# A change to a kernel

A Trainium2 kernel in raw Bass. Each change is traced through the code before it is run; then its result is given, and at the end why.

## The inputs

From the reference program:

~~~python
kernel_name = 'mk_flamingo_gated_d2_seqx_r8_6c0351'
~~~

The reference program's inputs, by name, type and shape:

~~~text
x: float32 [8, 128, 128]
ctx_1024: float32 [8, 128, 128]
mask_BxS2_bf1: bool [8, 128]
g_xattn: float32 [2]
g_ffn: float32 [2]
L0_xattn_W_reduce: float32 [128, 128]
L0_xattn_b_reduce: float32 [128]
L0_ffn_gate_w: float32 [2, 128]
L0_ffn_w1: float32 [2, 128, 512]
L0_ffn_b1: float32 [2, 512]
L0_ffn_w2: float32 [2, 512, 128]
L0_ffn_b2: float32 [2, 128]
L0_ffn_sw1: float32 [128, 512]
L0_ffn_sb1: float32 [512]
L0_ffn_sw2: float32 [512, 128]
L0_ffn_sb2: float32 [128]
L1_xattn_ln1_s: float32 [128]
L1_xattn_ln1_b: float32 [128]
L1_xattn_lnc_s: float32 [128]
L1_xattn_lnc_b: float32 [128]
L1_xattn_Wq: float32 [128, 1024]
L1_xattn_Wkv: float32 [128, 2048]
L1_xattn_null_kv: float32 [2, 64]
L1_xattn_Wo: float32 [1024, 128]
L1_xattn_lno_s: float32 [128]
L1_xattn_lno_b: float32 [128]
L1_ffn_gate_w: float32 [16, 128]
L1_ffn_gate_b: float32 [16]
L1_ffn_We1: float32 [16, 128, 64]
L1_ffn_be1: float32 [16, 64]
L1_ffn_We2: float32 [16, 64, 128]
L1_ffn_be2: float32 [16, 128]
L1_ffn_We3: float32 [16, 128, 64]
L1_ffn_be3: float32 [16, 64]
L1_ffn_ws1: float32 [128, 128]
L1_ffn_bs1: float32 [128]
L1_ffn_ws2: float32 [128, 128]
L1_ffn_bs2: float32 [128]
L1_ffn_ws3: float32 [128, 128]
L1_ffn_bs3: float32 [128]
~~~

## The kernel

This version passes the check below. Parts that the changes do not touch are left out, as marked.

~~~python
import concourse.bass as bass
from concourse import mybir
from contextlib import ExitStack
P = 128
B = 8
GB = 4
NG = B // GB
N = GB * P
HEADS = 16
PAIRS = HEADS // 2
WINDOW = 20
FC = 4
EXPERTS = 16
EC = 8
STEPS = NG * PAIRS * GB // 2
LAG = 3
NEG_BIG = -100000000.0
MASKED = -1e30
PAD = -2e38
LOW = -1e38
TAKEN = -3e38
EPS0, EPS1 = 1e-5, 1e-6
# ... lines 23 to 29 stand in the diff
    fp32, fp32r, bf16, u8 = mybir.dt.float32, mybir.dt.float32r, mybir.dt.bfloat16, mybir.dt.uint8
    ALU = mybir.AluOpType
    ACT = mybir.ActivationFunctionType
    AX = mybir.AxisListType
    with ExitStack() as stack:
        def sb(name, shape, dt=fp32):
            return stack.enter_context(nc.sbuf_tensor(name, shape, dt))
        def both(name, shape):
            with nc.sbuf_tensor(name + "_raw", shape, fp32) as plain:
                pass
            return plain, sb(name, shape, fp32r)
        def sem(name):
            return stack.enter_context(nc.semaphore(name))
        xr = sb("xr", [P, B, P])
        ctx = sb("ctx", [P, B, P])
        ctxT = sb("ctxT", [P, B * P])
        wredT = sb("wredT", [P, P])
        cols = sb("cols", [P, NCOLS])
        rows = sb("rows", [P, NROWS])
        gw = sb("gw", [P, EXPERTS])
        be2 = sb("be2", [EXPERTS, P])
        mask8 = sb("mask8", [1, B * P], u8)
        late_raw, late = both("late", [P, 2 * (EC + 1), P])
        wqT, wvT = late_raw[:, 0:8, :], late_raw[:, 8:16, :]
        shared, shared_r = both("shared", [P, 10 * N])
        wkblk, woblk = (shared[:, k * 4 * N:(k + 1) * 4 * N].rearrange("p (c r n) -> p c r n", c=8, r=2)
                        for k in range(2))
        part = [shared[:, k * N:(k + 1) * N] for k in range(10)]
        ident = sb("ident", [P, P])
        band = sb("band", [P, P])
        mhalf = sb("mhalf", [P, GB])
        warm = sb("warm", [P, GB])
        selr = sb("selr", [64, EC * P], fp32r)
        ones = sb("ones", [1, P], bf16)
        maskb = sb("maskb", [1, B * P], bf16)
# ... lines 65 to 71 left out
        Graw, G1 = both("G1", [P, HEADS, P])
        G = [sb("G0", [P, HEADS, P], fp32r), G1]
        wnull = [sb(f"wnull{k}", [P, HEADS], fp32r) for k in range(2)]
# ... lines 75 to 83 left out
        Wvo_raw, Wvo1 = (t[:, 0:4 * N].rearrange("p (h n) -> p h n", h=HEADS) for t in (shared, shared_r))
        Wvo = [sb("Wvo", [P, HEADS, P], fp32r), Wvo1]
# ... lines 86 to 90 left out
        wnf = sb("wnf", [P, HEADS])
# ... lines 92 to 144 left out
        pmn = sb("pmn", [P, 16, 2])
        t1 = sb("t1", [P, 16])
        t2 = sb("t2", [P, 16])
        t3 = sb("t3", [P, 16])
        gsp = sb("gsp", [P, GB, 12])
        gsr = sb("gsr", [P, GB, 12])
        top8 = sb("top8", [P, GB, 8])
        want = sb("want", [P, GB, 8])
        keep = sb("keep", [P, GB, 4])
        pen = sb("pen", [P, GB, 4])
        skp = sb("skp", [P, GB, EXPERTS])
        msp = sb("msp", [P, GB, 24])
        msr = sb("msr", [P, GB, 24])
        comb = [sb(f"comb{g}", [P, GB, EXPERTS]) for g in range(NG)]
        cTf = [sb(f"cTf{g}", [EXPERTS, N]) for g in range(NG)]
        cTs = [sb(f"cTs{g}", [64, N], fp32r) for g in range(NG)]
        sa, su, graw = free[0:2], free[2:4], part[4:7]
        gT = uT + [[shared_r[:, k * N:(k + 1) * N] for k in range(2)]]
        bank = [stack.enter_context(nc.psum_tensor(f"bank{k}", [P, N], fp32)) for k in range(8)]
        ld = {n: sem("ld_" + n) for n in
              ["x0", "x1", "ctx", "ctxT", "wredT", "cols", "rows", "w1", "w2", "wqk", "wvo", "moe", "small"]}
        consts = sem("consts")
        late_consts = sem("late_consts")
        prep = sem("prep")
        tanh_done = sem("tanh_done")
        var_ready = sem("var_ready")
        rstd_ready = sem("rstd_ready")
        dch = sem("dve_chain")
        xh_ready = sem("xh_ready")
        kr_full, kr_sb = sem("kr_full"), sem("kr_sb")
        xT_full, xT_sb = sem("xT_full"), sem("xT_sb")
        s0_full, sm_ready = sem("s0_full"), sem("sm_ready")
        p0_ready = sem("p0_ready")
        pT0_full, pT0_sb = sem("pT0_full"), sem("pT0_sb")
        o0_full, x1_ready = sem("o0_full"), sem("x1_ready")
# ... lines 180 to 186 stand in the diff
        cn_hi, cn_lo = sem("cn_hi"), sem("cn_lo")
        fT_hi, xn_raw, xn_hi = sem("fT_hi"), sem("xn_raw"), sem("xn_hi")
        pT_hi, x3_hi, x3T_sb = sem("pT_hi"), sem("x3_hi"), sem("x3T_sb")
        fm_ready = sem("fm_ready")
        fT_full, fT_sb = sem("fT_full"), sem("fT_sb")
        up_full, h_raw, h_hi = sem("up_full"), sem("h_raw"), sem("h_hi")
        h_hi_dve = sem("h_hi_dve")
        h_lo = [sem("h_lo_even"), sem("h_lo_odd")]
        dn_done = sem("dn_done")
        accT_sb, acc_full, x2_ready = sem("accT_sb"), sem("acc_full"), sem("x2_ready")
        cn_raw, cn_ready = sem("cn_raw"), sem("cn_ready")
        cnT_full, cnT_sb = sem("cnT_full"), sem("cnT_sb")
        x2T_full, xnT_sb = sem("x2T_full"), sem("xnT_sb")
        misc_full, misc_read = sem("misc_full"), sem("misc_read")
        t_full, t_sb = sem("t_full"), sem("t_sb")
        s_full, nm_ready, exp_done = sem("s_full"), sem("nm_ready"), sem("exp_done")
        d0_ready, pz_ready, p0n_ready = sem("d0_ready"), sem("pz_ready"), sem("p0n_ready")
        rr_ready, pn_ready = sem("rr_ready"), sem("pn_ready")
        pT_full, pT_sb = sem("pT_full"), sem("pT_sb")
        u_full, u_hi, u_sb = sem("u_full"), sem("u_hi"), sem("u_sb")
        out_done, o_full, o_read = sem("out_done"), sem("o_full"), sem("o_read")
        oT_full, oT_sb = sem("oT_full"), sem("oT_sb")
        xb_ready, x3_ready = sem("xb_ready"), sem("x3_ready")
        ex_ready, comb_ready = sem("ex_ready"), sem("comb_ready")
        chi_ready, c_ready = sem("chi_ready"), sem("c_ready")
        h1_full, h3_full, cb_full = sem("h1_full"), sem("h3_full"), sem("cb_full")
        silu_done, su_done, g_raw = sem("silu_done"), sem("su_done"), sem("g_raw")
        g_lo_dve = sem("g_lo_dve")
        g_hi, g_lo, dn1_done = sem("g_hi"), sem("g_lo"), sem("dn1_done")
        yT_sb, y_full = sem("yT_sb"), sem("y_full")
        x4_ready, stored = sem("x4_ready"), sem("stored")
        NCONST = 7
        LN0, LN1, LN2, LNX = 0, 2, 4, 6
        GRP = [slice(g * GB, (g + 1) * GB) for g in range(NG)]
        def bc(ap, n):
# ... lines 222 to 230 left out
        def wait_gated(engine, m):
            engine.wait_ge(g_lo, min(m + 1, LAST))
            if m >= LAST:
                engine.wait_ge(g_lo_dve, m + 1 - LAST)
# ... lines 235 to 238 left out
        def by_head(t, s):
            g, hp, bp = step(s)
            first = g * GB + 2 * bp
            return t[:, first:first + 2, 2 * hp:2 * hp + 2].rearrange("p b h -> p h b")
# ... lines 243 to 246 left out
        def _(sp):
# ... lines 248 to 254 left out
            for r in range(2):
                half = slice(64 * r, 64 * r + 64)
# ... lines 257 to 261 left out
            for r in range(2):
                half = slice(64 * r, 64 * r + 64)
# ... lines 264 to 279 left out
        def _(pool):
# ... lines 281 to 287 left out
            def power():
                nonlocal n_ln
                n_ln += 1
                pool.wait_ge(var_ready, n_ln)
                k = (n_ln - 1) % 2
                pool.tensor_tensor(rstd[:, k, :], ve[:, k, :], mhalf[:, :], op=ALU.pow).then_inc(rstd_ready, 1)
            put(pool.memset(mhalf[:, :], -0.5))
# ... lines 295 to 299 left out
                                   base=WINDOW, pattern=[[-1, P]], channel_multiplier=1), True)
            put(pool.affine_select(out=band[:, :], in_=band[:, :], compare_op=ALU.is_ge, fill=NEG_BIG,
                                   base=WINDOW, pattern=[[1, P]], channel_multiplier=-1))
            put(pool.memset(rs0[:, :, :], 0.0))
            assert done[consts] == NCONST
            power()
            power()
            pool.memset(shared[:, 4 * N:8 * N], 0.0).then_inc(blk_clear2, 1)
            put(pool.memset(nvblk[:, :, :], 0.0), False, late_consts)
            put(pool.memset(nkblk[:, :], 0.0), False, late_consts)
            put(pool.memset(selr[:, :].bitcast(fp32), 0.0), True, late_consts)
            for half in range(2):
                put(pool.affine_select(out=selr[:, :].rearrange("k (c r m) -> k c r m", c=EC, r=2),
                                       in_=selr[:, :].bitcast(fp32).rearrange("k (c r m) -> k c r m", c=EC, r=2),
                                       compare_op=ALU.not_equal, fill=1.0, base=-32 * half,
                                       pattern=[[-2, EC], [-1, 2], [0, 64]], channel_multiplier=1),
                    True, late_consts)
            put(pool.memset(ones[:, :], 1.0), False, late_consts)
            put(pool.memset(gsp[:, :, :], PAD), False, late_consts)
            put(pool.memset(msp[:, :, :], PAD), False, late_consts)
            put(pool.memset(want[:, :, :], PAD), False, late_consts)
            for g in range(NG):
                put(pool.memset(cTs[g][:, :].bitcast(fp32), 0.0), False, late_consts)
            def context_affine(g):
                pool.wait_ge(cn_raw, g + 1)
                pool.tensor_tensor(cn[:, GRP[g], :], cn[:, GRP[g], :], rep(rows[:, R_LNCS:R_LNCS + P], GB),
                                   op=ALU.mult).then_inc(cn_ready, 1)
                pool.wait_ge(cn_ready, 2 * g + 1)
                pool.tensor_tensor(cn[:, GRP[g], :], cn[:, GRP[g], :], rep(rows[:, R_LNCB:R_LNCB + P], GB),
                                   op=ALU.add).then_inc(cn_ready, 1)
            power()
            power()
            context_affine(0)
            power()
            def low(pair, whole, chunks, event):
# ... lines 335 to 343 stand in the diff
                if n == 0:
                    pool.wait_ge(w2_hi, 1)
                    low(w2s, w2raw, slice(8, 12), (w2_lo, 1))
            def hidden_low(u):
                pool.wait_ge(h_hi_dve, u // 2 + 1)
                pool.tensor_tensor(hT[u % 3][1], hraw[u % 4], hT[u % 3][0].bitcast(fp32),
                                   op=ALU.subtract).then_inc(h_lo[1], 1)
            def context_low(g):
                pool.wait_ge(cn_hi, g + 1)
                pool.tensor_tensor(cns[1][:, GRP[g], :], cn[:, GRP[g], :],
                                   cns[0][:, GRP[g], :].bitcast(fp32), op=ALU.subtract).then_inc(cn_lo, 1)
            def attention_input(g):
                pool.wait_ge(x2_ready, g + 1)
                pool.wait_ge(prep, 10)
                pool.tensor_tensor(xb[g][:, :, :], xr[:, GRP[g], :], rep(bt[:, :], GB),
                                   op=ALU.add).then_inc(xb_ready, 1)
            def normalise(s):
                pool.wait_ge(rr_ready, s + 1)
                pool.tensor_tensor(pr[s % 3][:, :, :], pr[s % 3][:, :, :], bc(rr[:, s % 2, :], P),
                                   op=ALU.mult).then_inc(pn_ready, 1)
            def output_gain(g):
                pool.wait_ge(o_read, g + 1)
                pool.tensor_tensor(z[g][:, :, :], z[g][:, :, :], rep(st[:, :], GB),
                                   op=ALU.mult).then_inc(xb_ready, 1)
            def output_add(g):
                pool.wait_ge(xb_ready, NG + g + 1)
                pool.tensor_tensor(xr[:, GRP[g], :], z[g][:, :, :], xb[g][:, :, :],
                                   op=ALU.add).then_inc(x3_ready, 1)
            for u in range(1, 24, 2):
                if u == 1:
                    power()
                if u == 17:
                    power()
                hidden_low(u)
                if u in (3, 7):
# ... lines 379 to 402 stand in the diff
                                   op=ALU.subtract).then_inc(d0_ready, 1)
            def null_prob(s):
                pool.tensor_tensor(by_head(p0n, s), two(pz[:, s % 2, :]), two(rr[:, s % 2, :]),
                                   op=ALU.mult).then_inc(p0n_ready, 1)
            for k in range(STEPS + 1):
                if k:
                    normalise(k - 1)
                    null_prob(k - 1)
# ... lines 411 to 417 stand in the diff
                if k in (21, 24):
                    power()
                if k == 22:
                    output_gain(0)
                if k == 23:
                    output_add(0)
                if 8 <= k < 17:
                    m, third = divmod(k - 8, 3)
                    pool.wait_ge(we_hi, k - 7)
                    low((we1s, we3s, we2s)[m], (we1raw, we3raw, we2raw)[m], slice(3 * third, 3 * third + 3), (we_lo, 1))
            def gated_low(m):
# ... lines 429 to 436 stand in the diff
            power()
            for m in range(2, LAST):
                gated_low(m)
        @block.tensor
        def _(pe):
            def product(dst, a, b, start=True, stop=True):
                pe.matmul(dst, a[0], b[0], start=start, stop=False, skip_group_check=True)
                pe.matmul(dst, a[0], b[1], start=False, stop=False, skip_group_check=True)
                return pe.matmul(dst, a[1], b[0], start=False, stop=stop, skip_group_check=True)
            def turn_back(k, event):
                for b in range(GB):
                    mm = pe.transpose(bank[k][:, b * P:(b + 1) * P], accT[:, b * P:(b + 1) * P], ident[:, :])
                mm.then_inc(event, 1)
            def window_keys(g):
                pe.matmul(bank[g][:, :], wredT[:, :], ctxT[:, g * N:(g + 1) * N],
                          start=True, stop=True).then_inc(kr_full, 1)
            def window_rows(g):
                pe.wait_ge(xh_ready, LN0 + g + 1)
                for b in range(GB):
                    mm = pe.transpose(bank[2 + g][:, b * P:(b + 1) * P], xh[g][:, b, :], ident[:, :])
                mm.then_inc(xT_full, 1)
            def window_scores(g):
                pe.wait_ge(kr_sb, g + 1)
                pe.wait_ge(xT_sb, g + 1)
                for b in range(GB):
                    mm = pe.matmul(bank[4 + g][:, b * P:(b + 1) * P], xT[g][:, b * P:(b + 1) * P],
                                   krT[g][:, b * P:(b + 1) * P], start=True, stop=True)
                mm.then_inc(s0_full, 1)
            def window_turn(g):
                pe.wait_ge(p0_ready, GB * (g + 1))
                for b in range(GB):
                    mm = pe.transpose(bank[g][:, b * P:(b + 1) * P], p0[g][:, b, :], ident[:, :])
                mm.then_inc(pT0_full, 1)
            def window_values(g):
                pe.wait_ge(pT0_sb, g + 1)
# ... lines 472 to 568 left out
            def null_scores(g):
                misc(f"q0_{g}")
                pe.wait_ge(xnT_sb, g + 1)
                product(bank[5][0:HEADS, :], [w[:, :] for w in wnull], xnT[g]).then_inc(misc_full, 1)
            def fold_query(n):
# ... lines 574 to 576 left out
                product(bank[2][:, :], [w[:, n % 16, :] for w in G], xnT[n // 16]).then_inc(t_full, 1)
# ... lines 578 to 581 left out
            for u in range(24 + LAG):
# ... lines 583 to 601 left out
                if u == 24:
                    pe.wait_ge(gw_lo, 5)
# ... lines 604 to 613 left out
                mm.then_inc(misc_full, 1)
            def scores(s):
                g, hp, bp = step(s)
                if s >= 2:
                    pe.wait_ge(exp_done, 4 * (s - 1))
                first = (g * GB + 2 * bp) * P
                pe.matmul(bank[s % 2][:, :].rearrange("p (h n) -> p h n", h=2), ones[:, :],
                          rep(maskb[:, first:first + 2 * P], 2), start=True, stop=True)
                pe.wait_ge(t_sb, 2 * (s // 2) + 2)
                for i in range(4):
                    b = 2 * bp + i % 2
                    mm = pe.matmul(bank[s % 2][:, i * P:(i + 1) * P],
                                   tT[2 * (s // 2 % 2) + i // 2][:, b * P:(b + 1) * P],
                                   cnT[:, (g * GB + b) * P:(g * GB + b + 1) * P],
                                   start=False, stop=True, skip_group_check=True)
                mm.then_inc(s_full, 1)
            def turn_probs(s):
                pe.wait_ge(pn_ready, s + 1)
                if s:
                    pe.wait_ge(pT_sb, s)
                for i in range(4):
                    mm = pe.transpose(bank[3][:, i * P:(i + 1) * P], pr[s % 3][:, i, :], ident[:, :])
                mm.then_inc(pT_full, 1)
            def gather_context(s):
                g, hp, bp = step(s)
                pe.wait_ge(pT_sb, s + 1)
                if s:
                    pe.wait_ge(u_sb, s)
                for i in range(2):
                    def batch(t):
                        return t.rearrange("p (h b n) -> p h b n", h=2, b=2)[:, :, i, :]
                    mm = product(batch(bank[4][:, :]), [c[:, g * GB + 2 * bp + i, :] for c in cns],
                                 [batch(t) for t in pT[s % 2]])
                mm.then_inc(u_full, 1)
            def project(s):
# ... lines 649 to 655 stand in the diff
                                 start=(s % 16 == 0 and i == 0), stop=False)
                mm.then_inc(out_done, 1)
            def turn_null(g):
                misc(f"p0_{g}")
                pe.wait_ge(p0n_ready, 16 * g + 16)
                for b in range(GB):
                    mm = pe.transpose(bank[5][0:HEADS, b * P:(b + 1) * P], p0n[:, g * GB + b, :], ident[:, :])
                mm.then_inc(misc_full, 1)
            def add_null(g):
                pe.wait_ge(misc_read, MISC.index(f"p0_{g}") + 1)
                pe.matmul(bank[6 + g][:, :], nw[:, :], p0T, start=False, stop=True,
                          skip_group_check=True).then_inc(oT_full, 1)
            def turn_output(g):
                pe.wait_ge(oT_sb, g + 1)
                turn_back(6 + g, o_full)
            def moe_rows(g):
                misc(f"x3_{g}")
                pe.wait_ge(xh_ready, LNX + g + 1)
                for b in range(GB):
                    mm = pe.transpose(bank[5][:, b * P:(b + 1) * P], xh[g][:, b, :], ident[:, :])
                mm.then_inc(misc_full, 1)
            def moe_logits(g):
                misc(f"lg_{g}")
                for b in range(GB):
                    mm = product(bank[5][:, b * EXPERTS:(b + 1) * EXPERTS],
                                 [t[:, b * P:(b + 1) * P] for t in x3T[g]], [w[:, :] for w in gws])
                mm.then_inc(misc_full, 1)
            def moe_weights(g):
                misc(f"cT_{g}")
                pe.wait_ge(comb_ready, g + 1)
                for b in range(GB):
                    mm = pe.transpose(bank[5][0:EXPERTS, b * P:(b + 1) * P], comb[g][:, b, :], ident[:, :])
                mm.then_inc(misc_full, 1)
            def moe_up(m):
                g, n = divmod(m, 9)
# ... lines 691 to 723 left out
            for k in range(STEPS + 4):
# ... lines 725 to 730 left out
                if k >= 4:
                    project(k - 4)
                if k + 3 < STEPS:
                    fold_query(k + 3)
                if k == 2:
                    mlp_turn(1)
                if k == 7:
                    attention_rows(1)
                if k == 9:
                    null_scores(1)
                if k == 10:
                    turn_null_scores(1)
                if k == 32:
                    pe.wait_ge(we_lo, 9)
                    pe.wait_ge(exp_done, 4 * (STEPS - 1))
                    pe.wait_ge(t_sb, STEPS)
                    moe_up(0)
                if k == 34:
                    pe.wait_ge(exp_done, 4 * STEPS)
                    pe.wait_ge(pT_sb, STEPS)
                    moe_up(1)
                if 1 <= k <= STEPS:
                    turn_probs(k - 1)
                if k in (17, 33):
                    turn_null((k - 17) // 16)
                if k in (19, 35):
                    add_null((k - 19) // 16)
                if k == 20:
                    turn_output(0)
                if k == 26:
                    moe_rows(0)
                if k == 28:
                    moe_logits(0)
                if k == 34:
                    moe_weights(0)
# ... lines 766 to 775 stand in the diff
                    moe_down(m - 2)
                if m == 3:
                    moe_rows(1)
                if m == 5:
                    moe_logits(1)
                if m == 9:
                    moe_weights(1)
                if m in (4, 13):
                    moe_bias(m // 13)
                if m == 12:
                    moe_turn(0)
            moe_turn(1)
        @block.scalar
        def _(act):
            def copy(dst, src, **kw):
                return act.activation(dst, src, ACT.Copy, **kw)
            act.wait_ge(consts, 1)
            act.activation(warm[:, :], mhalf[:, :], ACT.Exp)
            act.wait_ge(ld["cols"], 16)
            for g in range(NG):
                act.wait_ge(kr_full, g + 1)
                act.activation(krT[g][:, :], bank[g][:, :], ACT.Identity, bias=col(C_BRED)).then_inc(kr_sb, 1)
            act.wait_ge(ld["rows"], 16)
            act.activation(tg[:, :], rows[:, R_G:R_G + 4], ACT.Tanh).then_inc(tanh_done, 1)
            for g in range(NG):
                act.wait_ge(xT_full, g + 1)
                copy(xT[g][:, :], bank[2 + g][:, :]).then_inc(xT_sb, 1)
            act.wait_ge(consts, NCONST)
            def window_exp(g):
                act.wait_ge(sm_ready, g + 1)
                for b in range(GB):
                    act.activation(p0[g][:, b, :], sm[g][:, b, :], ACT.Exp, bias=nm0[:, g, b:b + 1],
                                   accum_out=rs0[:, g, b:b + 1]).then_inc(p0_ready, 1)
            def window_probs(g):
                act.wait_ge(pT0_full, g + 1)
                copy(pT0[g][:, :], bank[g][:, :]).then_inc(pT0_sb, 1)
            def folded(n):
                act.wait_ge(gw_full, n + 1)
                whole, scale = (Graw, HEADS ** -0.5) if n < 4 else (Wvo_raw, 1.0)
                copy(whole[:, 4 * (n % 4):4 * (n % 4) + 4, :], b4(6 + n % 2), scale=scale).then_inc(gw_sb, 1)
            def high(pair, whole, chunks, event):
                copy(pair[0][:, chunks, :], whole[:, chunks, :]).then_inc(*event)
            def folded_high(n):
                w, whole = (G, Graw) if n < 4 else (Wvo, Wvo_raw)
                act.wait_ge(gw_sb, n + 1)
                high(w, whole, slice(4 * (n % 4), 4 * (n % 4) + 4), (gw_hi, 1))
# ... lines 822 to 831 left out
            def first_high(pair, whole, k, event):
                high(pair, whole, slice(4 * k, 4 * k + 4), event)
# ... lines 834 to 868 left out
            copy(wnf[:, :], bank[6][:, 0:HEADS], scale=HEADS ** -0.5)
            copy(nw[:, :], bank[6][0:HEADS, P:2 * P]).then_inc(gw_sb, 1)
            for u in range(24):
# ... lines 872 to 883 left out
                if u == 9:
                    act.wait_ge(gw_sb, 9)
                    copy(wnull[0][:, :], wnf[:, :]).then_inc(gw_hi, 1)
# ... lines 887 to 923 left out
            def output_copy(g):
                act.wait_ge(oT_full, g + 1)
                copy(accT[:, :], bank[6 + g][:, :]).then_inc(oT_sb, 1)
            def silu(m):
# ... lines 928 to 930 left out
                act.activation(sa[m % 2], bank[m % 2][:, :], ACT.Silu,
# ... lines 932 to 951 left out
            for k in range(STEPS + 3):
                if 2 <= k < STEPS + 2:
                    probs_high(k - 2)
                if k == 20:
                    output_copy(0)
                if k + 2 < STEPS:
                    t_copy(k + 2)
                if k == 8:
                    attention_rows(1)
                if k == 10:
                    null_copies(1)
                if k == 11:
                    null_score_copy(1)
                if k >= 3:
                    gathered_high(k - 3)
                if 8 <= k < 17:
                    m, third = divmod(k - 8, 3)
                    act.wait_ge(ld["moe"], 48)
                    high((we1s, we3s, we2s)[m], (we1raw, we3raw, we2raw)[m], slice(3 * third, 3 * third + 3), (we_hi, 1))
                if k == 0:
                    folded_high(7)
                if k == 1:
                    mlp_output(1)
                if k < STEPS:
                    act.wait_ge(nm_ready, k + 1)
                    if k >= 3:
                        act.wait_ge(pT_full, k - 2)
                    if k >= 2:
                        act.wait_ge(rr_ready, k - 1)
                    for i in range(4):
                        act.activation(pr[k % 3][:, i, :], bank[k % 2][:, i * P:(i + 1) * P], ACT.Exp,
                                       bias=nm[:, k % 2, i:i + 1],
                                       accum_out=rs[:, k % 2, i:i + 1]).then_inc(exp_done, 1)
                    act.wait_ge(d0_ready, k + 1)
                    if k >= 2:
                        act.wait_ge(p0n_ready, k - 1)
                    act.activation(pz[:, k % 2, :], d0[:, k % 2, :], ACT.Exp).then_inc(pz_ready, 1)
                if k == 26:
                    act.wait_ge(misc_full, misc_uses("x3_0"))
                    copy(x3T[0][0], bank[5][:, :]).then_inc(x3_hi, 1)
                if k == 28:
# ... lines 993 to 1003 stand in the diff
                if m > 1:
                    gated_high(m - 1)
                if m == 3:
                    act.wait_ge(misc_full, misc_uses("x3_1"))
                    copy(x3T[1][0], bank[5][:, :]).then_inc(x3_hi, 1)
                if m == 6:
                    act.wait_ge(misc_read, MISC.index("lg_1") + 1)
                    act.activation(ex[:, :, :], sh[:, :, :], ACT.Exp).then_inc(ex_ready, 1)
                if m == 9:
                    high_part(1)
                if m == 11:
                    moe_output(0)
            moe_output(1)
        @block.vector
        def _(dve):
            links = 0
            def link(ins):
                nonlocal links
                links += 1
                ins.then_inc(dch, 1)
                dve.wait_ge(dch, links)
            norms = [0, 0]
            def spread(src, scale, eps):
                for b in range(GB):
                    last = dve.bn_stats(stats[:, b, :], src(b))
                link(last)
                for b in range(GB):
                    last = dve.bn_aggr(mv[:, norms[0] % 2, b, :], stats[:, b, :])
                link(last)
                dve.tensor_scalar(ve[:, norms[0] % 2, :], mv[:, norms[0] % 2, :, 1], scale, eps, op0=ALU.mult,
                                  op1=ALU.add).then_inc(var_ready, 1)
                norms[0] += 1
            def scaled(src, dst, event):
                k = norms[1] % 2
                norms[1] += 1
                dve.wait_ge(rstd_ready, norms[1])
                for b in range(GB):
                    last = dve.tensor_scalar(dst(b), src(b), mv[:, k, b, 0:1], rstd[:, k, b:b + 1],
                                             op0=ALU.subtract, op1=ALU.mult)
                last.then_inc(*event)
            def norm(src, dst, event, scale, eps):
                spread(src, scale, eps)
                scaled(src, dst, event)
# ... lines 1047 to 1070 left out
            dve.tensor_tensor(gwd[:, :], rows[:, R_GW:R_GW + P], rows[:, R_GW + P:R_GW + 2 * P],
                              op=ALU.subtract).then_inc(prep, 1)
# ... lines 1073 to 1079 left out
            for r in range(2):
                half = slice(64 * r, 64 * r + 64)
# ... lines 1082 to 1096 left out
            def mlp_choice(g):
                scaled(rows_of(g), lambda b: xh[g][:, b, :], (xh_ready, 1))
                dve.wait_ge(xh_ready, LN1 + g + 1)
                link(dve.tensor_tensor(gtmp, xh[g][:, :, :], rep(gwd[:, :], GB), op=ALU.mult))
                link(dve.tensor_reduce(gd[:, :], gtmp, axis=AX.X, op=ALU.add))
            def mlp_masks(g):
                link(dve.tensor_scalar(m0[:, :], gd[:, :], 0.0, None, op0=ALU.is_ge))
                link(dve.tensor_tensor(xm0[g][:, :, :], xh[g][:, :, :], bc(m0[:, :], P), op=ALU.mult))
                dve.tensor_tensor(xm1[g][:, :, :], xh[g][:, :, :], xm0[g][:, :, :],
                                  op=ALU.subtract).then_inc(fm_ready, 1)
            def rows_low(g, k):
                dve.wait_ge(fT_hi, 3 * g + k + 1)
                dve.tensor_tensor(fT[g][k][1], bank[k][:, :], fT[g][k][0].bitcast(fp32),
                                  op=ALU.subtract).then_inc(fT_sb, 1)
            window_out(0)
            dve.wait_ge(prep, 8)
            spread(rows_of(0), 1.0, EPS0)
            mlp_choice(0)
            rows_low(0, 0)
            mlp_masks(0)
            window_out(1)
            spread(rows_of(1), 1.0, EPS0)
            def hidden_low(u):
                dve.wait_ge(h_hi, u // 2 + 1)
                dve.tensor_tensor(hT[u % 3][1], hraw[u % 4], hT[u % 3][0].bitcast(fp32),
                                  op=ALU.subtract).then_inc(h_lo[0], 1)
            def mlp_output(g):
                dve.wait_ge(acc_full, g + 1)
                dve.scalar_tensor_tensor(xr[:, GRP[g], :], b4(6 + g), tg[:, 2:3], xr[:, GRP[g], :],
                                         op0=ALU.mult, op1=ALU.add).then_inc(x2_ready, 1)
                dve.wait_ge(x2_ready, g + 1)
                spread(rows_of(g), 1.0 + EPS1, EPS0 * EPS1)
            def attention_norm(g):
                scaled(rows_of(g), lambda b: xh[g][:, b, :], (xh_ready, 1))
            def attention_rows(g):
                dve.wait_ge(xn_hi, g + 1)
                dve.tensor_tensor(xnT[g][1], raw[g], xnT[g][0].bitcast(fp32), op=ALU.subtract).then_inc(xnT_sb, 1)
            def hidden_high(u):
                dve.wait_ge(h_raw, u + 1)
# ... lines 1136 to 1141 stand in the diff
                if u == 0:
                    rows_low(0, 1)
# ... lines 1144 to 1151 stand in the diff
                    dve.tensor_scalar(maskb[:, :], mask8[:, :], -1.0, -MASKED, op0=ALU.add,
                                      op1=ALU.mult).then_inc(prep, 1)
                if u == 8:
                    for k in range(3):
                        rows_low(1, k)
                if u == 14:
                    mlp_output(0)
                if u == 16:
                    attention_norm(0)
                if u == 20:
                    attention_rows(0)
            def shift(s):
                null = by_head(ns0, s)
                dve.wait_ge(s_full, s + 1)
                if s == 0:
                    dve.wait_ge(misc_read, MISC.index("s0_0") + 1)
                if s == 16:
                    dve.wait_ge(misc_read, MISC.index("s0_1") + 1)
                if s >= 2:
                    dve.wait_ge(exp_done, 4 * (s - 1))
                    dve.wait_ge(d0_ready, s - 1)
                link(dve.tensor_reduce(nmx[:, s % 2, :], b4(s % 2), axis=AX.X, op=ALU.max, negate=True))
                dve.tensor_tensor(two(nm[:, s % 2, :]), two(nmx[:, s % 2, :]), null, op=ALU.min).then_inc(nm_ready, 1)
            def sums(s):
                dve.wait_ge(pz_ready, s + 1)
                if s >= 2:
                    dve.wait_ge(p0n_ready, s - 1)
                link(dve.tensor_tensor(rt[:, :], rs[:, s % 2, :], pz[:, s % 2, :], op=ALU.add))
                dve.reciprocal(rr[:, s % 2, :], rt[:, :]).then_inc(rr_ready, 1)
            def probs_copy(s):
                dve.wait_ge(pT_hi, s + 1)
                dve.tensor_tensor(pT[s % 2][1], bank[3][:, :], pT[s % 2][0].bitcast(fp32),
                                  op=ALU.subtract).then_inc(pT_sb, 1)
            def gathered_low(s):
                dve.wait_ge(u_hi, s + 1)
                dve.tensor_tensor(uT[s % 2][1], bank[4][:, :], uT[s % 2][0].bitcast(fp32),
                                  op=ALU.subtract).then_inc(u_sb, 1)
# ... lines 1189 to 1211 left out
            def gate_start(g):
# ... lines 1213 to 1215 left out
                dve.tensor_tensor(sh[:, :, :], lg, bc(g4[:, :], EXPERTS), op=ALU.subtract).then_inc(misc_read, 1)
# ... lines 1217 to 1249 left out
            def low_part(g):
# ... lines 1251 to 1253 left out
                dve.tensor_tensor(cTs[g][32:32 + EXPERTS, :], cTf[g][:, :],
                                  cTs[g][0:EXPERTS, :].bitcast(fp32), op=ALU.subtract).then_inc(c_ready, 1)
            def gated(m):
                g, n = divmod(m, 9)
                dve.wait_ge(silu_done, m + 1)
                dve.wait_ge(h3_full, m + 1)
                if m >= 3:
                    wait_gated(dve, m - 3)
                dve.scalar_tensor_tensor(su[m % 2] if n else graw[m % 3], bank[2 + m % 2][:, :],
                                         col(C_BE3 + (n + 8) % 9), sa[m % 2], op0=ALU.add,
                                         op1=ALU.mult).then_inc(su_done, 1)
                if n:
                    dve.wait_ge(cb_full, 8 * g + n)
                    dve.wait_ge(su_done, m + 1)
                    dve.tensor_tensor(graw[m % 3], su[m % 2], bank[4][:, :], op=ALU.mult).then_inc(g_raw, 1)
            def gated_low(m):
                dve.wait_ge(g_hi, m + 1)
                dve.tensor_tensor(gT[m % 3][1], graw[m % 3], gT[m % 3][0].bitcast(fp32),
                                  op=ALU.subtract).then_inc(g_lo_dve, 1)
# ... lines 1273 to 1275 left out
                                         op0=ALU.mult, op1=ALU.add).then_inc(x4_ready, 1)
            def moe_rows(g):
                dve.wait_ge(x3_hi, g + 1)
                dve.tensor_tensor(x3T[g][1], bank[5][:, :], x3T[g][0].bitcast(fp32),
                                  op=ALU.subtract).then_inc(misc_read, 1)
            for k in range(STEPS + 4):
                if 1 <= k <= STEPS:
                    sums(k - 1)
                if k < STEPS:
                    shift(k)
                if 2 <= k < STEPS + 2:
                    probs_copy(k - 2)
                if 3 <= k < STEPS + 3:
                    gathered_low(k - 3)
                if k in (17, 33):
                    null_probs((k - 17) // 16)
                if k == 8:
                    attention_rows(1)
                if k == 21:
                    output_spread(0)
                if k == 22:
                    output_scaled(0)
                if k == 24:
                    moe_spread(0)
                if k == 25:
                    moe_scaled(0)
                if k == 27:
                    moe_rows(0)
                if k == 28:
                    gate_start(0)
                if k == 3:
                    mlp_output(1)
                if k == 4:
                    attention_norm(1)
                if 29 <= k < 34:
# ... lines 1311 to 1318 stand in the diff
                if m == 1:
                    moe_spread(1)
                if m == 2:
                    moe_scaled(1)
                if m == 4:
                    moe_rows(1)
                if m == 5:
                    gate_start(1)
                if m == 6:
                    gate_probs(1)
                    gate_pairs(1)
                if m == 7:
                    gate_groups(1)
                    gate_lower(1)
                if m == 8:
                    gate_experts(1)
                if m == 9:
                    low_part(1)
                if m == 12:
                    moe_output(0)
                if m > LAST:
                    gated_low(m - 1)
            gated_low(17)
            moe_output(1)
def kernel(x, ctx_1024, mask_BxS2_bf1, g_xattn, g_ffn, L0_xattn_W_reduce, L0_xattn_b_reduce,
           L0_ffn_gate_w, L0_ffn_w1, L0_ffn_b1, L0_ffn_w2, L0_ffn_b2, L0_ffn_sw1, L0_ffn_sb1,
           L0_ffn_sw2, L0_ffn_sb2, L1_xattn_ln1_s, L1_xattn_ln1_b, L1_xattn_lnc_s, L1_xattn_lnc_b,
           L1_xattn_Wq, L1_xattn_Wkv, L1_xattn_null_kv, L1_xattn_Wo, L1_xattn_lno_s,
           L1_xattn_lno_b, L1_ffn_gate_w, L1_ffn_gate_b, L1_ffn_We1, L1_ffn_be1, L1_ffn_We2,
           L1_ffn_be2, L1_ffn_We3, L1_ffn_be3, L1_ffn_ws1, L1_ffn_bs1, L1_ffn_ws2, L1_ffn_bs2,
           L1_ffn_ws3, L1_ffn_bs3):
    import numpy as np
    import concourse.bacc as bacc
    from concourse.bass_utils import run_bass_kernel_spmd
    A = np.asarray
# ... lines 1354 to 1401 left out
~~~

## The check

Each version is built for the chip and then run in the instruction-level simulator with its race detector on. The run must end, and the outputs must be finite and agree with the reference within bounds. A version can fail by a data race, a semaphore race, a deadlock, NaN or inf, wrong values, a read of memory that it has not written, or a refusal by the build. The simulator fills memory that was never written with NaN and refuses most reads of bytes that still belong to an earlier tile. The race detector takes semaphore waits and drains, with what follows from them, as order. Queue order serves between TensorE's matmuls and transposes, except in the row-tile case below; on another engine it does not order a compute instruction's write after an earlier compute instruction's read, whatever the distance. It also counts as data races, when nothing orders them, two engines on one PSUM bank and 32-partition quadrant, reads included; two matmuls from different row tiles of one tiling mode into one bank and quadrant; and two Pool instructions in which different Q7 cores both read or both write the same 16 partitions, the cores being counted from each operand's start partition. A wait on an engine's compute instruction covers its earlier compute instructions. Most reads of SBUF or PSUM bytes last written under another tensor's name are refused, padding included.

## Change 1, to the kernel above

~~~diff
--- before.py
+++ after.py
@@ -23,7 +23,7 @@
 C_BRED, C_B1, C_LN1S, C_LN1B, C_BE1, C_BE3, C_NK, C_NV, C_B2, C_BS2, NCOLS = (
     0, 1, 13, 14, 15, 24, 33, 34, 35, 38, 39)
 R_GW, R_LNCS, R_LNCB, R_LNOS, R_LNOB, R_GB, R_G, NROWS = 0, 256, 384, 512, 640, 768, 784, 788
-LAST = 16
+LAST = 14
 MISC = ["q0_0", "s0_0", "x2_1", "q0_1", "s0_1", "p0_0", "x3_0", "lg_0", "p0_1", "cT_0", "x3_1", "lg_1", "cT_1"]
 def gated_layers(nc, x, ctx_in, ctxT_in, wredT_in, cols_in, rows_in, w1_in, w2_in, wqT_in, wkT_in,
                  wvT_in, wo_in, gw_in, we1_in, we3_in, we2_in, be2_in, mask_in, out):
@@ -180,7 +180,7 @@
         blk_clear = sem("blk_clear")
         blk_clear2 = sem("blk_clear2")
         gw_full, gw_sb = sem("gw_full"), sem("gw_sb")
-        gw_hi, gw_lo = sem("gw_hi"), sem("gw_lo")
+        gw_hi, gw_lo, wvo_lo = sem("gw_hi"), sem("gw_lo"), sem("wvo_lo")
         w1_hi, w1_lo = sem("w1_hi"), sem("w1_lo")
         w2_hi, w2_lo = sem("w2_hi"), sem("w2_lo")
         we_hi, we_lo = sem("we_hi"), sem("we_lo")
@@ -335,9 +335,8 @@
                 pool.tensor_tensor(pair[1][:, chunks, :], whole[:, chunks, :],
                                    pair[0][:, chunks, :].bitcast(fp32), op=ALU.subtract).then_inc(*event)
             def folded_low(n):
-                pool.wait_ge(gw_hi, n + 1 + n // 4)
-                w, whole = (G, Graw) if n < 4 else (Wvo, Wvo_raw)
-                low(w, whole, slice(4 * (n % 4), 4 * (n % 4) + 4), (gw_lo, 1))
+                pool.wait_ge(gw_hi, n + 6)
+                low(Wvo, Wvo_raw, slice(4 * n, 4 * n + 4), (wvo_lo, 1))
             for n, k in enumerate((2, 0, 1)):
                 pool.wait_ge(w1_hi, n + 1)
                 low(w1s, w1raw, slice(4 * k, 4 * k + 4), (w1_lo, 1))
@@ -379,24 +378,14 @@
                     k = (u - 3) // 4
                     pool.wait_ge(w2_hi, 2 + k)
                     low(w2s, w2raw, slice(4 * k, 4 * k + 4), (w2_lo, 1))
-                if u == 1:
-                    folded_low(0)
                 if u == 5:
-                    folded_low(1)
                     context_affine(1)
-                if u == 9:
-                    folded_low(2)
-                    folded_low(3)
-                if u == 11:
-                    pool.wait_ge(gw_hi, 5)
-                    pool.tensor_tensor(wnull[1][:, :], wnf[:, :], wnull[0][:, :].bitcast(fp32),
-                                       op=ALU.subtract).then_inc(gw_lo, 1)
                 if u in (11, 13):
                     context_low((u - 11) // 2)
                 if u == 19:
                     attention_input(0)
                 if u in (15, 21, 23):
-                    folded_low({15: 4, 21: 5, 23: 6}[u])
+                    folded_low({15: 0, 21: 1, 23: 2}[u])
             def null_shift(s):
                 pool.wait_ge(nm_ready, s + 1)
                 pool.tensor_tensor(two(d0[:, s % 2, :]), two(nm[:, s % 2, :]), by_head(ns0, s),
@@ -411,7 +400,7 @@
                 if k < STEPS:
                     null_shift(k)
                 if k == 0:
-                    folded_low(7)
+                    folded_low(3)
                 if k == 4:
                     power()
                     attention_input(1)
@@ -429,8 +418,8 @@
                 pool.wait_ge(g_hi, m + 1)
                 pool.tensor_tensor(gT[m % 3][1], graw[m % 3], gT[m % 3][0].bitcast(fp32),
                                    op=ALU.subtract).then_inc(g_lo, 1)
+            power()
             gated_low(0)
-            power()
             output_gain(1)
             output_add(1)
             gated_low(1)
@@ -649,7 +638,7 @@
                 g, hp, bp = step(s)
                 pe.wait_ge(u_sb, s + 1)
                 if g == 0:
-                    pe.wait_ge(gw_lo, 6 + hp // 2)
+                    pe.wait_ge(wvo_lo, hp // 2 + 1)
                 for i in range(2):
                     mm = product(bank[6 + g][:, bp * 2 * P:(bp + 1) * 2 * P], [w[:, 2 * hp + i, :] for w in Wvo],
                                  [t[:, i * 2 * P:(i + 1) * 2 * P] for t in uT[s % 2]],
@@ -766,10 +755,10 @@
             for m in range(1, 20):
                 if 2 <= m < 18:
                     moe_up(m)
+                if m == 1:
+                    turn_output(1)
                 if m < 18:
                     moe_spread_weights(m)
-                if m == 1:
-                    turn_output(1)
                 if m in (2, 11):
                     pe.wait_ge(o_read, 1 + m // 11)
                 if m >= 2:
@@ -993,11 +982,12 @@
                     act.wait_ge(misc_read, MISC.index("lg_0") + 1)
                     act.activation(ex[:, :, :], sh[:, :, :], ACT.Exp).then_inc(ex_ready, 1)
                 if k == 34:
+                    act.activation(warm[:, :], mhalf[:, :], ACT.Silu)
                     high_part(0)
+            output_copy(1)
             silu(0)
             act.wait_ge(out_done, STEPS)
             gated_high(0)
-            output_copy(1)
             for m in range(1, 19):
                 if m < 18:
                     silu(m)
@@ -1136,6 +1126,11 @@
                 if u >= 3:
                     dve.wait_ge(dn_done, u - 2)
                 dve.tensor_copy(hT[u % 3][0], hraw[u % 4]).then_inc(h_hi_dve, 1)
+            def folded_low(n):
+                dst = slice(4 * n, 4 * n + 4)
+                dve.wait_ge(gw_hi, n + 1)
+                dve.tensor_tensor(G[1][:, dst, :], Graw[:, dst, :], G[0][:, dst, :].bitcast(fp32),
+                                  op=ALU.subtract).then_inc(gw_lo, 1)
             for u in range(0, 24, 2):
                 hidden_low(u)
                 hidden_high(u + 1)
@@ -1144,8 +1139,16 @@
                     rows_low(0, 2)
                     mlp_choice(1)
                 if u == 2:
+                    mlp_choice(1)
+                if u == 4:
                     mlp_masks(1)
-                if u == 4:
+                if u in (4, 6, 10, 12):
+                    folded_low({4: 0, 6: 1, 10: 2, 12: 3}[u])
+                if u == 12:
+                    dve.wait_ge(gw_hi, 5)
+                    dve.tensor_tensor(wnull[1][:, :], wnf[:, :], wnull[0][:, :].bitcast(fp32),
+                                      op=ALU.subtract).then_inc(gw_lo, 1)
+                if u == 6:
                     dve.wait_ge(ld["small"], 48)
                     link(dve.tensor_copy(gws[0][:, :], gw[:, :]))
                     dve.tensor_tensor(gws[1][:, :], gw[:, :], gws[0][:, :].bitcast(fp32), op=ALU.subtract).then_inc(prep, 1)
@@ -1311,8 +1314,8 @@
                     (gate_probs, gate_pairs, gate_groups, gate_lower, gate_experts)[k - 29](0)
                 if k == 35:
                     low_part(0)
-                    gated(0)
             output_spread(1)
+            gated(0)
             output_scaled(1)
             for m in range(1, 18):
                 gated(m)
~~~

### Trace

1. The hunks in order.
- `LAST` goes 16 to 14: it sets the split of `gated_low` between Pool (`g_lo`) and Vector (`g_lo_dve`).
- New semaphore `wvo_lo`.
- Pool `folded_low(n)` now covers only `Wvo`: it waits `gw_hi >= n + 6` and increments `wvo_lo`.
- The Pool loop over odd `u` loses the four `G` folds and the `wnull[1]` subtraction; the `Wvo` folds are renumbered 0, 1, 2.
- Pool at k == 0 does `folded_low(3)`.
- The Pool tail does `power()` before `gated_low(0)`.
- TensorE `project` waits on `wvo_lo` at `hp // 2 + 1`.
- TensorE issues `turn_output(1)` before `moe_spread_weights(1)`.
- ScalarE gains a Silu on `warm` at k == 34, and `output_copy(1)` moves ahead of `silu(0)`.
- Vector gains `folded_low` for `G` and the `wnull[1]` subtraction, both on `gw_lo`.
- In the Vector even-`u` loop, `mlp_choice(1)` is added at u == 2, `mlp_masks(1)` moves to u == 4, and the `gws` block moves to u == 6. The folds sit at u = 4, 6, 10, 12.
- Vector `gated(0)` moves after `output_spread(1)`.

2. `LAST`. Pool runs `gated_low(0)`, `gated_low(1)`, then `range(2, 14)`: m = 0 to 13, 14 increments of `g_lo`. Vector runs `if m > LAST: gated_low(m - 1)` for m = 15, 16, 17, giving 14, 15, 16, then `gated_low(17)`: four increments of `g_lo_dve`. `wait_gated(14)` asks for `g_lo >= 14` and `g_lo_dve >= 1`; m = 17 asks for `g_lo_dve >= 4`. The counts close.

3. `gw_hi` thresholds. The old wait was `n + 1 + n // 4`, which for n = 4 to 7 gives 6, 7, 8, 9. The new Pool wait `n + 6` for n = 0 to 3 gives the same. The old n = 0 to 3 gave 1 to 4, which the Vector version's `n + 1` repeats, and the `wnull` wait of 5 is kept.

4. `gw_lo` and `wvo_lo`. Only Vector increments `gw_lo` now: four folds and `wnull`, 5 in all. TensorE waits `gw_lo, 5` at u == 24, which matches. In the old code `project` waited `6 + hp // 2`, the 6th to 9th increments; now it waits 1 to 4 on `wvo_lo`, and Pool makes four of those at u = 15, 21, 23 and k = 0. These counts close as well.

5. Operands of the moved folds. `G[1]` is written by `tensor_tensor` from `Graw` and `G[0]` on Vector, all in SBUF at partition 0, and `Graw` was an operand of the same subtraction on Pool. The expression is unchanged, so legality does not turn on the engine here.

6. The Vector even-`u` loop, first trips, after the diff. The hunk shows `mlp_choice(1)` as an unmarked context line after `rows_low(0, 2)`, under the printed `if u == 0:`. It shows a second one, with a plus, under `if u == 2:`. The header `-1144,8 +1139,16` confirms this: 8 old lines (`rows_low`, `mlp_choice`, `if u == 2`, `mlp_masks`, `if u == 4`, and three more) and 16 new ones. The first call is not removed, so `mlp_choice(1)` runs at u = 0 and at u = 2.

7. What does a second call cost? `mlp_choice(g)` begins with `scaled(...)`, which does `k = norms[1] % 2`, `norms[1] += 1`, `dve.wait_ge(rstd_ready, norms[1])`. Each `scaled` takes one `rstd_ready`, and each of those comes from one Pool `power()`. That in turn waits `pool.wait_ge(var_ready, n_ln)`, fed by one Vector `spread`.

8. Count the powers. Pool has two after the constants, two before `context_affine(0)` and one after it: 5. At u == 1 comes the 6th and at u == 17 the 7th. In the later loop k == 4 gives the 8th, k = 21 and 24 the 9th and 10th. One at the start of the tail is the 11th, and the one after `output_add(1)`/`gated_low(1)` is the 12th. Twelve normalisations (window, context, MLP, attention, output, MoE, twice each) fit twelve powers.

9. Is a spread still unclaimed when u == 2 arrives, so that the extra `scaled` could be met? Some early Vector lines are left out, but `scaled` claims spreads in order through `norms[1] % 2`. For `mlp_choice(0)` to use the statistics of `spread(rows_of(0), ...)`, issued just before it, every earlier spread must already be claimed. Then `spread(rows_of(1), 1.0, EPS0)` is the only one left, and `mlp_choice(1)` at u = 0 claims it. So `norms[0] == norms[1]` afterwards, 6 by the count of step 8. The lines between, `hidden_low(0)`, `hidden_high(1)` and `rows_low`, hold no spread.

10. At u = 2, after `hidden_low(2)` and `hidden_high(3)`, the added call makes `norms[1] = 7` and waits `rstd_ready >= 7`. The seventh `power()` is Pool's at u == 17, and it waits `var_ready >= 7`. The seventh `spread` is in `mlp_output(0)`, issued by Vector at u == 14, behind the blocked wait. Vector waits for Pool and Pool for Vector. No other engine increments `rstd_ready` or `var_ready`, so no schedule escapes.

11. Does the engine even get past this some other way, or does another fault come earlier? Pool stops sooner still, at `hidden_low(5)`, which waits `h_hi_dve >= 3`. Vector has given only two by then, from `hidden_high(1)` and `hidden_high(3)`. Pool therefore never reaches its `power()` at u == 17. Before the stop, the changed code that has run is only the removal of Pool's fold at u == 1. The new folds at u = 4 onward, the Silu warm-up and the reordered tail all lie past it. In the printed lines nothing earlier supplies a race or an unwritten read.

12. The remaining places, briefly. In the tail, `output_copy(1)` needs `oT_full` from `add_null(1)` at k == 35, and `turn_output(1)` follows it. `output_spread(1)` then feeds `power()`, ahead of `gated_low(0)` on Pool. Vector issues `output_spread(1)` before `gated(0)`, which agrees with that order. No cycle shows there.

13. Weighing. The counts of `LAST`, `gw_lo`, `wvo_lo` and `gw_hi` all close. The doubled `mlp_choice(1)` asks for a seventh `rstd_ready` before the seventh variance is issued on the same queue. That is certain on every schedule and is met before any other changed access could fail. The forecast is a hang.

Verdict before the run: it deadlocks (chance of passing: 2 in 100).

### Result

The version deadlocked.

~~~text
DeadlockException: Deadlock detected!
simulate(): machine quiescent with 34 timeline(s) still parked — deadlock:
  core 0 I-150: parked on SemWait { wait: SyncWait { sync_type: semaphore, id: 159, ant_name: Some("h_hi_dve"), wait_mode: sem_ge_imm, wait_value: Some(3), wait_reg: None }, receive_overhead_ns: 35 }
  core 0 I-2388: parked on SemWait { wait: SyncWait { sync_type: semaphore, id: 154, ant_name: Some("fT_full"), wait_mode: sem_ge_imm, wait_value: Some(5), wait_reg: None }, receive_overhead_ns: 8 }
[cut]
~~~

## Trying a fix

Steps 6 to 11 found this fault. The message shows `h_hi_dve` short of 3, step 11's stop behind the doubled `mlp_choice(1)`; `fT_full` short of 5 likely wants the masks behind it. One call must go; removing the u == 0 call completes the move.

~~~diff
--- before.py
+++ after.py
@@ -1138,5 +1138,4 @@
                     rows_low(0, 1)
                     rows_low(0, 2)
-                    mlp_choice(1)
                 if u == 2:
                     mlp_choice(1)
~~~

With one `mlp_choice(1)`, Vector claims the sixth `rstd_ready` at u == 2 and `mlp_output(0)` issues the seventh variance before its own claim. The risk is the later placement: `mlp_masks(1)` at u == 4 follows `hidden_low(4)` and `hidden_high(5)`, and left-out TensorE or ScalarE lines may want the masks before they feed those. The moved folds and reordered tail, hidden until now, also run for the first time. A pass is likelier than not. Chance of passing: 66 in 100.

The patched version passed the check.

The run confirms that one `mlp_choice(1)` ends the hang and that `mlp_masks(1)` at u == 4 is not too late; the patched version was not run on a chip. The patch cures the fault and gives up no part of the change. Deleting the call at u == 2 would also leave one claim, but was not run. The link to `fT_full` rests on left-out lines.

## Why change 1 failed

The deciding rule comes from the code: a wait whose only increment depends on a later instruction of the same queue cannot end. Before the change only the call at u == 0 existed, so the seventh claim was `attention_norm(0)` at u == 16, behind the seventh `spread` at u == 14. A chip would hang as well; the Trainium skill's page on debugging hangs lists unsatisfiable semaphore waits as a cause.

The trace in hindsight. The forecast was right, and by the real cause. Step 6 found the doubled call from the hunk's context line and its line counts, steps 7 to 10 made it a wait that cannot end, and step 11 named the wait that the message prints. Recounted, the printed code has twelve powers, which fit step 8's twelve normalisations, though the window and context spreads stand in left-out lines; the other counts agree too, the 14 plus 4 low parts and the 5 and 4 increments of `gw_lo` and `wvo_lo`. Step 9 rests partly on left-out early Vector lines. The patched version keeps every other edit, so the new `LAST`, the moved folds and the reordered tail pass the check together, though none was tested alone.

To carry over. When a call that claims a counted semaphore is moved to a later trip, check that the old call is really gone, context lines included, and match each claim to the producer that must be issued before it.
